# A change to a kernel

A Trainium2 kernel in Tile for eight cores. Each change is traced through the code before it is run; then its result is given, and at the end why.

## The inputs

From the reference program:

~~~python
kernel_name = 'mk_xattn_ffn_d1_seqx_r8_8ed88a'
~~~

The reference program's inputs, by name, type and shape, before any split over the cores:

~~~text
x: bfloat16 [8, 56, 128]
ctx_1024: bfloat16 [8, 1500, 128]
L0_xattn_Wq: bfloat16 [128, 1024]
L0_xattn_Wkv: bfloat16 [128, 2048]
L0_xattn_Wo: bfloat16 [1024, 128]
L0_xattn_g_in: bfloat16 [128]
L0_xattn_g_out: bfloat16 [128]
L0_xattn_null_kv: bfloat16 [2, 64]
L0_ffn_w_gate: bfloat16 [512, 128]
L0_ffn_w_up: bfloat16 [512, 128]
L0_ffn_w_down: bfloat16 [128, 512]
~~~

## The kernel

This version passes the check below. Lines that stand in the diff are not repeated here, as marked.

~~~python
# ... lines 1 to 307 stand in the diff
~~~

## The check

Each version is built for the chip and then run in the instruction-level simulator with its race detector on. The run must end, and the outputs must be finite and agree with the reference within bounds. A version can fail by a data race, a semaphore race, a deadlock, NaN or inf, wrong values, a read of memory that it has not written, or a refusal by the build. The simulator fills memory that was never written with NaN and refuses most reads of bytes that still belong to an earlier tile. Tile gives a tile its slot at its first write; tiles of one tag take their slots in the order in which the code first writes them, while other ready work may be reordered; a deadlock over slots is found when the kernel is built.

## Change 1, to the kernel above

~~~diff
--- before.py
+++ after.py
@@ -1,307 +1,424 @@
-import numpy as np
-import ml_dtypes
 import concourse.bass as bass
 from concourse import mybir
+from concourse.masks import make_identity
 BF = mybir.dt.bfloat16
+F16 = mybir.dt.float16
 F32 = mybir.dt.float32
 ALU = mybir.AluOpType
 ACTF = mybir.ActivationFunctionType
 AX = mybir.AxisListType
-MAGIC = 12582912.0
+ET = mybir.EngineType
 N = 56
 R = 896
-SPLIT = 512
+CUT = 512
+ORDER = (1, 2, 3, 4, 5, 0)
+ROUND16 = 1536.0
+DMIN = 1e-5 * (1e-5 ** 0.5)
 def input_shard_spec():
     b = ("core_a", "core_b", "hbm")
     return {"x": (b, None, None), "ctx_1024": (b, None, None)}
-def _consts():
-    c = np.zeros((128, 1544), np.float32)
-    c[:, 0:128] = np.eye(128)
-    for g in range(7):
-        for p in range(128):
-            c[p, 128 + g * 56 + (g * 128 + p) % 56] = 1.0
-    for t in range(8):
-        for p in range(128):
-            c[p, 520 + t * 16 + 2 * t + p // 64] = 1.0
-    for r in range(896):
-        c[r // 56, 648 + r] = 1.0
-    return c.astype(ml_dtypes.bfloat16)
 def kernel(tc, ins, outs):
     nc = tc.nc
-    out = outs[0]
+    with tc.sbuf_pool(name="sb", bufs=1) as sb, tc.psum_pool(name="ps", bufs=1) as ps:
+        with tc.manual_schedule(engines={ET.PE, ET.DVE, ET.Activation, ET.Pool, ET.SP}):
+            _body(tc, nc, sb, ps, ins, outs[0])
+def _body(tc, nc, sb, ps, ins, out):
+    pe, dve, act, pool, sp = nc.tensor, nc.vector, nc.scalar, nc.gpsimd, nc.sync
     x, ctx = ins["x"], ins["ctx_1024"]
-    cst = nc.inline_tensor(_consts(), name="cst_tab")
-    with tc.sbuf_pool(name="sb", bufs=1) as sb, tc.psum_pool(name="ps", bufs=1) as ps:
-        def T(shape, dt, name):
-            return sb.tile(shape, dt, name=name)
-        xs = T([N, 128], BF, "xs")
-        nc.sync.dma_start(out=xs[:], in_=x[0, :, :])
-        consts = T([128, 1544], BF, "consts")
-        nc.scalar.dma_start(out=consts[:], in_=cst[:, :])
-        ident = consts[:, 0:128]
-        wk = T([128, 1024], BF, "wk")
-        nc.sync.dma_start(out=wk[:], in_=ins["L0_xattn_Wkv"][:, 0:1024])
-        ctxs = T([128, 12, 128], BF, "ctxs")
-        nc.scalar.dma_start(out=ctxs[0:125], in_=ctx[0].rearrange("(p t) d -> p t d", t=12))
-        wq = T([128, 1024], BF, "wq")
-        nc.sync.dma_start(out=wq[:], in_=ins["L0_xattn_Wq"][:, :])
-        nk2 = T([128, 2], BF, "nk2")
-        gin = T([128, 1], BF, "gin")
-        with nc.allow_non_contiguous_dma(reason="small"):
-            nc.gpsimd.dma_start(out=gin[:], in_=ins["L0_xattn_g_in"].rearrange("(p o) -> p o", o=1))
-            nc.gpsimd.dma_start(out=nk2[0:64], in_=ins["L0_xattn_null_kv"].rearrange("j p -> p j"))
-            nc.gpsimd.dma_start(out=nk2[64:128], in_=ins["L0_xattn_null_kv"].rearrange("j p -> p j"))
-        wv = T([128, 1024], BF, "wv")
-        nc.sync.dma_start(out=wv[:], in_=ins["L0_xattn_Wkv"][:, 1024:2048])
-        wo = T([128, 8, 128], BF, "wo")
-        nc.scalar.dma_start(out=wo[:], in_=ins["L0_xattn_Wo"].rearrange("(t p) d -> p t d", p=128))
-        wf = T([128, 3, 512], BF, "wf")
-        nc.sync.dma_start(out=wf[:, 0, :], in_=ins["L0_ffn_w_gate"].rearrange("(p j) d -> p (j d)", j=4))
-        nc.scalar.dma_start(out=wf[:, 1, :], in_=ins["L0_ffn_w_up"].rearrange("(p j) d -> p (j d)", j=4))
-        nc.sync.dma_start(out=wf[:, 2, :], in_=ins["L0_ffn_w_down"][:, :])
-        gout = T([N, 128], BF, "gout")
-        nc.scalar.dma_start(out=gout[:], in_=ins["L0_xattn_g_out"][None, :].broadcast_to([N, 128]))
-        mhalf = T([128, 1], F32, "mhalf")
-        nc.gpsimd.memset(mhalf[:], -0.5)
-        onesf = T([128, 128], F32, "onesf")
-        nc.gpsimd.memset(onesf[:], 1.0)
-        def rsqrt(dst, src):
-            nc.gpsimd.tensor_tensor(dst, src, mhalf[0:N], op=ALU.pow)
-        def stats(src, nm):
-            st = T([N, 6], F32, nm + "st")
-            nc.vector.bn_stats(st[:], src)
-            mv = T([N, 2], F32, nm + "mv")
-            nc.vector.bn_aggr(mv[:], st[:])
-            return mv
-        mx = T([N, 1], F32, "mx")
-        nc.vector.reduce_max(mx[:], xs[:], axis=AX.X)
-        mv = stats(xs[:], "l1")
-        dd = T([N, 1], F32, "dd")
-        nc.vector.tensor_tensor(dd[:], mx[:], mv[:, 0:1], op=ALU.subtract)
-        nc.vector.tensor_scalar(dd[:], dd[:], dd[:], 1e-5, op0=ALU.mult, op1=ALU.mult)
-        nc.vector.tensor_tensor(dd[:], dd[:], mv[:, 1:2], op=ALU.add)
-        rs1 = T([N, 1], F32, "rs1")
-        rsqrt(rs1[:], dd[:])
-        yb = T([N, 128], BF, "yb")
-        nc.vector.tensor_scalar(yb[:], xs[:], mv[:, 0:1], rs1[:], op0=ALU.subtract, op1=ALU.mult)
-        psS = [ps.tile([128, 2, 512], F32, name=f"psS{i}") for i in range(2)]
-        psA = [ps.tile([128, 512], F32, name=f"psA{i}") for i in range(3)]
-        psM = ps.tile([128, 512], F32, name="psM")
-        def bank_bf(t):
-            return t.bitcast(BF)
-        wkT = T([128, 8, 128], BF, "wkT")
-        tb = psA[0][:].bitcast(BF)
-        for t in range(8):
-            nc.tensor.transpose(tb[:, t * 128:(t + 1) * 128], wk[:, t * 128:(t + 1) * 128], ident)
-        nc.vector.tensor_copy(wkT[:].rearrange("p t d -> p (t d)"), tb[:, 0:1024])
-        ctxT = T([128, 12, 128], BF, "ctxT")
-        nc.gpsimd.memset(ctxT[:, :, 125:128], 0.0)
-        ctxa = T([128, 12, 130], BF, "ctxa")
-        nc.gpsimd.memset(ctxa[:, :, 128:129], 1.0)
-        nc.gpsimd.memset(ctxa[96:128, 0, 0:128], 0.0)
-        nc.vector.tensor_copy(ctxa[:, 0, 129:130], ident[:, 125:126])
-        nc.vector.tensor_copy(ctxa[0:125, :, 0:128], ctxs[0:125])
-        for hlf, bank in ((0, psA[1]), (1, psA[2])):
-            tb = bank[:].bitcast(BF)
-            for t in range(6):
-                nc.tensor.transpose(tb[:, t * 128:t * 128 + 125], ctxs[0:125, hlf * 6 + t, :], ident[0:125, 0:125])
-            nc.vector.tensor_copy(ctxT[:, hlf * 6:hlf * 6 + 6, 0:125],
-                                  tb[:, 0:768].rearrange("p (t k) -> p t k", k=128)[:, :, 0:125])
-        tb = psM[:].bitcast(BF)
-        nc.tensor.transpose(tb[:, 0:N], yb[:], ident[0:N, 0:N])
-        ginf = T([128, 1], F32, "ginf")
-        nc.vector.tensor_copy(ginf[:], gin[:])
-        yT = T([128, N], BF, "yT")
-        nc.vector.tensor_scalar(yT[:], tb[:, 0:N], ginf[:], None, op0=ALU.mult)
-        qps = psS[0]
-        for t in range(8):
-            nc.tensor.matmul(qps[:, 0, t * 56:(t + 1) * 56], lhsT=wq[:, t * 128:(t + 1) * 128], rhs=yT[:],
-                             start=True, stop=True)
-        qbd = T([128, 8, 2, 56], BF, "qbd")
-        nc.gpsimd.memset(qbd[0:64, :, 1, :], 0.0)
-        nc.gpsimd.memset(qbd[64:128, :, 0, :], 0.0)
-        qv = qps[:, 0, 0:448].rearrange("p (t n) -> p t n", n=56)
-        nc.vector.tensor_copy(qbd[0:64, :, 0, :], qv[0:64])
-        nc.scalar.copy(qbd[64:128, :, 1, :], qv[64:128])
-        qflat = qbd[:].rearrange("p t j n -> p (t j n)")
-        k0c = T([128, 128], BF, "k0c")
-        nc.gpsimd.memset(k0c[:], 0.0)
-        nc.vector.tensor_copy(k0c[:, 125:126], nk2[:, 0:1])
-        qp = T([128, R], BF, "qp")
-        qpp = psS[1]
-        for t in range(8):
-            nc.tensor.matmul(qpp[:, t // 4, (t % 4) * 112:(t % 4 + 1) * 112], lhsT=wkT[:, t, :],
-                             rhs=qflat[:, t * 112:(t + 1) * 112], start=True, stop=True)
-        nc.vector.tensor_copy(qp[:, 0:448], qpp[:, 0, 0:448])
-        nc.scalar.copy(qp[:, 448:896], qpp[:, 1, 0:448])
-        sums = T([128, 3], F32, "sums")
-        junk = T([128, 512], BF, "junk")
+    Wq, Wkv, Wo = ins["L0_xattn_Wq"], ins["L0_xattn_Wkv"], ins["L0_xattn_Wo"]
+    nkv = ins["L0_xattn_null_kv"]
+    def T(shape, dt, name):
+        return sb.tile(shape, dt, name=name)
+    xs = T([N, 128], BF, "xs")
+    gB = T([N, 128], BF, "gB")
+    goB = T([N, 128], BF, "goB")
+    wq = T([128, 1024], BF, "wq")
+    wk = T([128, 1024], BF, "wk")
+    wv = T([128, 1024], BF, "wv")
+    wo = T([128, 8, 128], BF, "wo")
+    ctxs = T([128, 12, 128], BF, "ctxs")
+    wf = T([128, 3, 512], BF, "wf")
+    cview = ctx[0].rearrange("(p t) d -> p t d", t=12)
+    H1 = 640
+    sp.dma_start(out=xs[:], in_=x[0, :, :])
+    act.dma_start(out=gB[:], in_=ins["L0_xattn_g_in"][None, :].broadcast_to([N, 128]))
+    sp.dma_start(out=wq[:, 0:H1], in_=Wq[:, 0:H1])
+    act.dma_start(out=wk[:, 0:H1], in_=Wkv[:, 0:H1])
+    sp.dma_start(out=ctxs[0:125, 0:6, :], in_=cview[:, 0:6, :])
+    act.dma_start(out=ctxs[0:125, 6:12, :], in_=cview[:, 6:12, :])
+    sp.dma_start(out=wq[:, H1:1024], in_=Wq[:, H1:1024])
+    act.dma_start(out=wk[:, H1:1024], in_=Wkv[:, H1:1024])
+    act.preload_act_table(ACTF.Exp)
+    sp.dma_start(out=wv[:], in_=Wkv[:, 1024:2048])
+    sp.dma_start(out=wo[:], in_=Wo.rearrange("(t p) d -> p t d", p=128))
+    sp.dma_start(out=wf[:, 0, :], in_=ins["L0_ffn_w_gate"].rearrange("(p j) d -> p (j d)", j=4))
+    sp.dma_start(out=wf[:, 1, :], in_=ins["L0_ffn_w_up"].rearrange("(p j) d -> p (j d)", j=4))
+    sp.dma_start(out=wf[:, 2, :], in_=ins["L0_ffn_w_down"][:, :])
+    sp.dma_start(out=goB[:], in_=ins["L0_xattn_g_out"][None, :].broadcast_to([N, 128]))
+    warm = T([128, 512], BF, "warm")
+    dve.memset(warm[:], 0.0)
+    ident = T([128, 128], BF, "ident")
+    make_identity(nc, ident[:])
+    k0c = T([128, 128], BF, "k0c")
+    pool.memset(k0c[:], 0.0)
+    nvB = T([128, 128], BF, "nvB")
+    with nc.allow_non_contiguous_dma(reason="64 element column"):
+        pool.dma_start(out=k0c[0:64, 125:126], in_=nkv[0, :].rearrange("(p o) -> p o", o=1))
+        pool.dma_start(out=k0c[64:128, 125:126], in_=nkv[0, :].rearrange("(p o) -> p o", o=1))
+    for j in range(2):
+        pool.dma_start(out=nvB[:, j * 64:(j + 1) * 64], in_=nkv[1:2, :].broadcast_to([128, 64]))
+    mhalf = T([128, 1], F32, "mhalf")
+    pool.memset(mhalf[:], -0.5)
+    onesf = T([128, 128], F32, "onesf")
+    pool.memset(onesf[:], 1.0)
+    qbd = T([128, 8, 2, 56], BF, "qbd")
+    pool.memset(qbd[0:64, :, 1, :], 0.0)
+    pool.memset(qbd[64:128, :, 0, :], 0.0)
+    ctxT = T([128, 12, 128], BF, "ctxT")
+    pool.memset(ctxT[:, :, 125:128], 0.0)
+    ctxa = T([128, 12, 130], BF, "ctxa")
+    pool.memset(ctxa[:, :, 128:130], 1.0)
+    pool.memset(ctxa[96:128, 0, 0:128], 0.0)
+    hT = T([128, 64], BF, "hT")
+    pool.memset(hT[:], 0.0)
+    sc = T([128, 8], F32, "sc")
+    pool.memset(sc[:], 1.0)
+    OT = [T([128, 296], BF, f"OT{i}") for i in range(2)]
+    for o_ in OT:
+        pool.memset(o_[:, 224:296], 0.0)
+    ident16 = T([128, 128], F16, "ident16")
+    psS = [ps.tile([128, 2, 512], F32, name=f"psS{i}") for i in range(2)]
+    psA = [ps.tile([128, 512], F32, name=f"psA{i}") for i in range(3)]
+    psM = ps.tile([128, 512], F32, name="psM")
+    bM, bA = psM[:].bitcast(BF), [a[:].bitcast(BF) for a in psA]
+    def warmup(n, w=512):
+        for _ in range(n):
+            pe.matmul(psS[1][:, 1, 0:w], lhsT=warm[:, 0:128], rhs=warm[:, 0:w], start=True, stop=True)
+    def stats(src, nm):
+        st = T([N, 6], F32, nm + "st")
+        dve.bn_stats(st[:], src)
+        return st
+    def aggr(st, nm):
+        mv = T([N, 2], F32, nm + "mv")
+        dve.bn_aggr(mv[:], st[:])
+        return mv
+    warmup(5)
+    st1 = stats(xs[:], "l1")
+    mx = T([N, 1], F32, "mx")
+    dve.reduce_max(mx[:], xs[:], axis=AX.X)
+    mv1 = aggr(st1, "l1")
+    xg = T([N, 128], BF, "xg")
+    dve.scalar_tensor_tensor(xg[:], xs[:], mv1[:, 0:1], gB[:], op0=ALU.subtract, op1=ALU.mult)
+    dd = T([N, 1], F32, "dd")
+    dve.tensor_tensor(dd[:], mx[:], mv1[:, 0:1], op=ALU.subtract)
+    pe.transpose(bM[:, 0:N], xg[:], ident[0:N, 0:N])
+    xT = T([128, N], BF, "xT")
+    act.copy(xT[:], bM[:, 0:N])
+    e1 = T([N, 1], F32, "e1")
+    dve.tensor_scalar(e1[:], dd[:], dd[:], 1e-5, op0=ALU.mult, op1=ALU.mult)
+    v1 = T([N, 1], F32, "v1")
+    dve.tensor_tensor(v1[:], e1[:], mv1[:, 1:2], op=ALU.add)
+    rs1 = T([N, 1], F32, "rs1")
+    pool.tensor_tensor(rs1[:], v1[:], mhalf[0:N], op=ALU.pow)
+    def q_mm(t, bank):
+        pe.matmul(bank, lhsT=wq[:, t * 128:(t + 1) * 128], rhs=xT[:], start=True, stop=True)
+    for t in range(5):
+        q_mm(t, psS[0][:, 0, t * 56:(t + 1) * 56])
+    qv = psS[0][:, 0, 0:280].rearrange("p (t n) -> p t n", n=56)
+    act.copy(qbd[0:64, 0:5, 0, :], qv[0:64])
+    act.copy(qbd[64:128, 0:5, 1, :], qv[64:128])
+    wkT = T([128, 8, 128], BF, "wkT")
+    for t in range(5):
+        pe.transpose(bA[0][:, t * 128:(t + 1) * 128], wk[:, t * 128:(t + 1) * 128], ident[:])
+    dve.tensor_copy(wkT[:, 0:5, :].rearrange("p t d -> p (t d)"), bA[0][:, 0:640])
+    diag = T([N, N], F32, "diag")
+    dve.tensor_scalar(diag[:], ident[0:N, 0:N], rs1[:], None, op0=ALU.mult)
+    pe.matmul(psM[:, 128:128 + N], lhsT=onesf[0:N, :], rhs=diag[:], start=True, stop=True)
+    rsB = T([128, N], F32, "rsB")
+    dve.tensor_copy(rsB[:], psM[:, 128:128 + N])
+    for t in range(6):
+        pe.transpose(bA[1][:, t * 128:t * 128 + 125], ctxs[0:125, t, :], ident[0:125, 0:125])
+    act.copy(ctxT[:, 0:6, 0:125], bA[1][:, 0:768].rearrange("p (t k) -> p t k", k=128)[:, :, 0:125])
+    qflat = qbd[:].rearrange("p t j n -> p (t j n)")
+    def qp_mm(t, dst, a=0, b=112):
+        pe.matmul(dst, lhsT=wkT[:, t, :], rhs=qflat[:, t * 112 + a:t * 112 + b], start=True, stop=True)
+    qp = T([128, R], BF, "qp")
+    def qp_evac(c0, c1, src):
+        c = c0
+        while c < c1:
+            e = min(c1, (c // 56 + 1) * 56) if c % 56 else c + ((c1 - c) // 56) * 56
+            if e == c:
+                e = c1
+            o = c % 56
+            w = e - c
+            if w > 56:
+                dve.tensor_tensor(qp[:, c:e].rearrange("p (h n) -> p h n", n=56),
+                                  src[:, c - c0:e - c0].rearrange("p (h n) -> p h n", n=56),
+                                  rsB[:].unsqueeze(1).broadcast_to([128, w // 56, 56]), op=ALU.mult)
+            else:
+                dve.tensor_tensor(qp[:, c:e], src[:, c - c0:e - c0], rsB[:, o:o + w], op=ALU.mult)
+            c = e
+    for t in range(4):
+        qp_mm(t, psS[1][:, 0, t * 112:(t + 1) * 112])
+    qp_mm(4, psS[1][:, 0, 448:512], 0, 64)
+    qp_evac(0, CUT, psS[1][:, 0, :])
+    for t in range(6):
+        pe.transpose(bA[2][:, t * 128:t * 128 + 125], ctxs[0:125, 6 + t, :], ident[0:125, 0:125])
+    dve.tensor_copy(ctxT[:, 6:12, 0:125], bA[2][:, 0:768].rearrange("p (t k) -> p t k", k=128)[:, :, 0:125])
+    dve.tensor_copy(ctxa[:, 0, 129:130], ident[:, 125:126])
+    dve.tensor_copy(ctxa[0:125, 0:6, 0:128], ctxs[0:125, 0:6, :])
+    dve.tensor_copy(ctxa[0:125, 6:12, 0:128], ctxs[0:125, 6:12, :])
+    P = T([128, 12, R], BF, "P")
+    qs = T([128, R], BF, "qs")
+    lrec = T([128, 7], F32, "lrec")
+    p0n = T([128, 7], F32, "p0n")
+    an = T([128, 7, 128], BF, "an")
+    nvp = T([128, 7, 128], BF, "nvp")
+    atT = T([128, R], BF, "atT")
+    def acc(g):
+        if g < 3:
+            return psA[0][:, g * 130:(g + 1) * 130]
+        if g == 3:
+            return psA[1][:, 0:130]
+        return psA[2][:, (g - 4) * 130:(g - 3) * 130]
+    steps = [(0, tp) for tp in ORDER] + [(1, tp) for tp in ORDER]
+    rng = ((0, CUT, (0, 1, 2, 3)), (CUT, R, (4, 5, 6)))
+    def scores(i):
+        part, tp = steps[i]
+        c0, c1, _ = rng[part]
+        S = psS[i % 2]
+        for k in range(2):
+            t = 2 * tp + k
+            pe.matmul(S[:, k, 0:c1 - c0], lhsT=ctxT[:, t, :], rhs=qp[:, c0:c1], start=True, stop=(t > 0))
+            if t == 0:
+                pe.matmul(S[:, k, 0:c1 - c0], lhsT=k0c[:], rhs=qs[:, c0:c1], start=False, stop=True)
+        act.activation(P[:, 2 * tp:2 * tp + 2, c0:c1], S[:, :, 0:c1 - c0], ACTF.Exp, scale=0.125)
+    def attend(i):
+        part, tp = steps[i]
+        _, _, gs = rng[part]
+        for k in range(2):
+            t = 2 * tp + k
+            kk = 126 if t == 0 else 125
+            cc = 130 if t == 0 else 129
+            for g in gs:
+                first = (tp == ORDER[0] and k == 0 and g in (0, 3, 4))
+                pe.matmul(acc(g)[:, 0:cc], lhsT=P[0:kk, t, g * 128:(g + 1) * 128], rhs=ctxa[0:kk, t, 0:cc],
+                          start=first, stop=(tp == ORDER[-1] and k == 1), skip_group_check=True)
+    def normalise(gs, engs):
+        g0, n = gs[0], len(gs)
+        a = acc(g0)
+        if n > 1:
+            bank = psA[0] if g0 == 0 else psA[2]
+            v = bank[:, 0:n * 130].rearrange("p (g c) -> p g c", c=130)
+            dve.reciprocal(lrec[:, g0:g0 + n], v[:, :, 128])
+        else:
+            dve.reciprocal(lrec[:, g0:g0 + 1], a[:, 128:129])
+        for g, e in zip(gs, engs):
+            if e is dve:
+                dve.tensor_scalar(an[:, g, :], acc(g)[:, 0:128], lrec[:, g:g + 1], None, op0=ALU.mult)
+            else:
+                act.activation(an[:, g, :], acc(g)[:, 0:128], ACTF.Copy, scale=lrec[:, g:g + 1])
+        for g in gs:
+            dve.tensor_scalar(p0n[:, g:g + 1], acc(g)[:, 129:130], lrec[:, g:g + 1], None, op0=ALU.mult)
+    def nulls(gs):
+        for g in gs:
+            dve.tensor_scalar(nvp[:, g, :], nvB[:], p0n[:, g:g + 1], None, op0=ALU.mult)
+    def flip(gs, engs):
+        for i, g in enumerate(gs):
+            pe.transpose(bM[:, i * 128:(i + 1) * 128], an[:, g, :], ident[:])
+        w = len(gs) * 128
+        c0 = gs[0] * 128
+        if len(engs) == 1:
+            dve.tensor_copy(atT[:, c0:c0 + w], bM[:, 0:w])
+        else:
+            h = w * 2 // 3 // 2 * 2
+            dve.tensor_copy(atT[:, c0:c0 + h], bM[:, 0:h])
+            act.copy(atT[:, c0 + h:c0 + w], bM[:, h:w])
+    def heads(half, bank):
+        base = half * 448
+        for t in range(half * 4, half * 4 + 4):
+            c = t * 112
+            pe.matmul(bank[:, c - base:c - base + 112], lhsT=wv[:, t * 128:(t + 1) * 128], rhs=atT[:, c:c + 112],
+                      start=(t == half * 4), stop=False, skip_group_check=True)
+        for g in range(7):
+            a, b = max(g * 128, base), min((g + 1) * 128, base + 448)
+            if a < b:
+                pe.matmul(bank[:, a - base:b - base], lhsT=nvp[:, g, :], rhs=ident[:, a - g * 128:b - g * 128],
+                          start=False, stop=True, skip_group_check=True)
+        ov = bank[:, 0:448].rearrange("p (t j n) -> p t j n", j=2, n=56)
+        dst = OT[half][:, 0:224].rearrange("p (t n) -> p t n", n=56)
+        dve.tensor_copy(dst[0:64], ov[0:64, :, 0, :])
+        (dve.tensor_copy if half == 0 else act.copy)(dst[64:128], ov[64:128, :, 1, :])
+    o128 = psA[0][:, 0:128]
+    def project(half):
+        for t in range(half * 4, half * 4 + 4):
+            pe.matmul(o128, lhsT=OT[half][:, (t % 4) * 56:(t % 4) * 56 + 128], rhs=wo[:, t, :], start=(t == 0), stop=(t == 7))
+    sums = T([128, 3], F32, "sums")
+    junk = T([128, 512], BF, "junk")
+    wmean = T([128, 3], F32, "wmean")
+    thr = T([128, 6], F32, "thr")
+    wt = T([128, 3, 512], BF, "wt")
+    wtT = T([128, 3, 512], BF, "wtT")
+    def ffn_mean():
         for m in range(3):
-            nc.vector.tensor_reduce(sums[:, m:m + 1], wf[:, m, :], axis=AX.X, op=ALU.add, apply_absolute_value=True)
-        tot = psA[2]
-        nc.tensor.matmul(tot[:, 256:259], lhsT=onesf[:], rhs=sums[:], start=True, stop=True)
-        wmean = T([128, 3], F32, "wmean")
-        nc.vector.tensor_scalar(wmean[:], tot[:, 256:259], 1.0 / 65536.0, 1e-5, op0=ALU.mult, op1=ALU.max)
-        thr = T([128, 6], F32, "thr")
-        nc.vector.tensor_scalar(thr[:, 0:3], wmean[:], 0.5, None, op0=ALU.mult)
-        nc.vector.tensor_scalar(thr[:, 3:6], wmean[:], -0.5, None, op0=ALU.mult)
-        wt = T([128, 3, 512], BF, "wt")
-        for m in range(3):
-            nc.vector.tensor_scalar(junk[:], wf[:, m, :], thr[:, 3 + m:4 + m], None, op0=ALU.is_lt)
-            nc.vector.scalar_tensor_tensor(wt[:, m, :], wf[:, m, :], thr[:, m:m + 1], junk[:], op0=ALU.is_gt,
-                                           op1=ALU.subtract)
-        wtT = T([128, 3, 512], BF, "wtT")
-        def ffn_transposes(m):
-            tb = psM[:].bitcast(BF)
-            for j in range(4):
-                src = wt[:, m, j * 128:(j + 1) * 128] if m < 2 else \
-                    wt[:, 2, :].rearrange("p (q j) -> p j q", j=4)[:, j, :]
-                nc.tensor.transpose(tb[:, j * 128:(j + 1) * 128], src, ident)
-            nc.vector.tensor_copy(wtT[:, m, :], tb[:, 0:512])
-        wvT = T([128, 8, 128], BF, "wvT")
-        tb = psM[:].bitcast(BF)
-        for t in range(8):
-            nc.tensor.transpose(tb[:, t * 128:(t + 1) * 128], wv[:, t * 128:(t + 1) * 128], ident)
-        nc.vector.tensor_copy(wvT[:].rearrange("p t d -> p (t d)"), tb[:, 0:1024])
-        wp = T([128, 2, 8, 128], BF, "wp")
-        for q2 in range(2):
-            for par, bank in ((0, psM), (1, psA[2])):
-                for i in range(4):
-                    t = q2 * 4 + i
-                    nc.tensor.matmul(bank[:, i * 128:(i + 1) * 128], lhsT=wvT[par * 64:par * 64 + 64, t, :],
-                                     rhs=wo[par * 64:par * 64 + 64, t, :], start=True, stop=True)
-                nc.vector.tensor_copy(wp[:, par, q2 * 4:q2 * 4 + 4, :].rearrange("p h d -> p (h d)"), bank[:])
-        nvf = T([128, 1], F32, "nvf")
-        nc.vector.tensor_copy(nvf[:], nk2[:, 1:2])
-        nvb = T([128, 8, 16], BF, "nvb")
-        nc.vector.tensor_scalar(nvb[:].rearrange("p t c -> p (t c)"), consts[:, 520:648], nvf[:], None, op0=ALU.mult)
-        for t in range(8):
-            nc.tensor.matmul(psM[0:16, 0:128], lhsT=nvb[:, t, :], rhs=wo[:, t, :], start=(t == 0), stop=(t == 7))
-        nvw = T([16, 128], BF, "nvw")
-        nc.vector.tensor_copy(nvw[:], psM[0:16, 0:128])
-        nvg = T([128, 7, 128], BF, "nvg")
-        for c, (a, b) in enumerate(((0, 4), (4, 7))):
-            for g in range(a, b):
-                nc.tensor.matmul(psM[:, (g - a) * 128:(g - a + 1) * 128], lhsT=consts[0:16, 648 + g * 128:648 + (g + 1) * 128],
-                                 rhs=nvw[:], start=True, stop=True)
-            nc.vector.tensor_copy(nvg[:, a:b, :].rearrange("p g d -> p (g d)"), psM[:, 0:(b - a) * 128])
-        for m in range(3):
-            ffn_transposes(m)
-        P = T([128, 12, R], BF, "P")
-        atT = T([128, R], BF, "atT")
-        lrec = T([128, 7], F32, "lrec")
-        an = T([128, 7, 128], BF, "an")
-        ep = T([128, 7, 56], BF, "ep")
-        def acc(g):
-            if g < 3:
-                return psA[0][:, g * 130:(g + 1) * 130]
-            if g == 3:
-                return psA[1][:, 0:130]
-            return psA[2][:, (g - 4) * 130:(g - 3) * 130]
-        for part, (c0, c1, gs) in enumerate(((0, 512, (0, 1, 2, 3)), (512, 896, (4, 5, 6)))):
-            w = c1 - c0
-            for tp in range(6):
-                S = psS[tp % 2]
-                for k in range(2):
-                    t = 2 * tp + k
-                    nc.tensor.matmul(S[:, k, 0:w], lhsT=ctxT[:, t, :], rhs=qp[:, c0:c1], start=True, stop=(t > 0))
-                    if t == 0:
-                        nc.tensor.matmul(S[:, k, 0:w], lhsT=k0c[:], rhs=qflat[:, c0:c1], start=False, stop=True)
-                nc.scalar.activation(P[:, 2 * tp:2 * tp + 2, c0:c1], S[:, :, 0:w], ACTF.Exp, scale=0.125)
-                for k in range(2):
-                    t = 2 * tp + k
-                    kk = 126 if t == 0 else 125
-                    for g in gs:
-                        first = (t == 0 and g in (0, 3, 4))
-                        a = acc(g)
-                        nc.tensor.matmul(a if t == 0 else a[:, 0:129], lhsT=P[0:kk, t, g * 128:(g + 1) * 128],
-                                         rhs=ctxa[0:kk, t, 0:(130 if t == 0 else 129)],
-                                         start=first, stop=(t == 11), skip_group_check=True)
-            for g in gs:
-                a = acc(g)
-                nc.vector.reciprocal(lrec[:, g:g + 1], a[:, 128:129])
-                nc.vector.tensor_scalar(an[:, g, :], a[:, 0:128], lrec[:, g:g + 1], None, op0=ALU.mult)
-                nc.vector.tensor_scalar(ep[:, g, :], consts[:, 128 + g * 56:128 + (g + 1) * 56], a[:, 129:130],
-                                        lrec[:, g:g + 1], op0=ALU.mult, op1=ALU.mult)
-            tb = psM[:].bitcast(BF)
-            for g in gs:
-                nc.tensor.transpose(tb[:, (g - gs[0]) * 128:(g - gs[0] + 1) * 128], an[:, g, :], ident)
-            nc.vector.tensor_copy(atT[:, c0:c1], tb[:, 0:w])
-        o = psA[1][0:N, 256:384]
-        for h in range(16):
-            nc.tensor.matmul(o, lhsT=atT[:, h * 56:(h + 1) * 56], rhs=wp[:, h % 2, h // 2, :], start=(h == 0), stop=False)
-        for g in range(7):
-            nc.tensor.matmul(o, lhsT=ep[:, g, :], rhs=nvg[:, g, :], start=False, stop=(g == 6))
-        om = T([N, 1], F32, "om")
-        nc.vector.reduce_max(om[:], o, axis=AX.X)
-        mv2 = stats(o, "l2")
-        e2 = T([N, 1], F32, "e2")
-        nc.vector.tensor_scalar(e2[:], om[:], om[:], 1e-5, op0=ALU.mult, op1=ALU.mult)
-        nc.vector.tensor_tensor(e2[:], e2[:], mv2[:, 1:2], op=ALU.add)
-        rs2 = T([N, 1], F32, "rs2")
-        rsqrt(rs2[:], e2[:])
-        sg = T([N, 1], F32, "sg")
-        nc.vector.tensor_scalar(sg[:], om[:], 0.0, -2.0, op0=ALU.is_lt, op1=ALU.mult)
-        nc.vector.tensor_scalar(sg[:], sg[:], 1.0, rs2[:], op0=ALU.add, op1=ALU.mult)
-        z = T([N, 128], F32, "z")
-        nc.vector.tensor_scalar(z[:], o, mv2[:, 0:1], sg[:], op0=ALU.subtract, op1=ALU.mult)
-        nc.vector.tensor_tensor(z[:], z[:], gout[:], op=ALU.mult)
-        nc.vector.tensor_tensor(z[:], z[:], xs[:], op=ALU.add)
-        mv3 = stats(z[:], "l3")
-        rs3 = T([N, 1], F32, "rs3")
-        v3 = T([N, 1], F32, "v3")
-        nc.vector.tensor_scalar(v3[:], mv3[:, 1:2], 1e-5, None, op0=ALU.add)
-        rsqrt(rs3[:], v3[:])
-        hn = T([N, 128], F32, "hn")
-        nc.vector.tensor_scalar(hn[:], z[:], mv3[:, 0:1], rs3[:], op0=ALU.subtract, op1=ALU.mult)
-        am = T([N, 1], F32, "am")
-        nc.vector.tensor_reduce(am[:], hn[:], axis=AX.X, op=ALU.max, apply_absolute_value=True)
-        nc.vector.tensor_scalar(am[:], am[:], 1e-5, 1.0 / 127.0, op0=ALU.max, op1=ALU.mult)
-        ia = T([N, 1], F32, "ia")
-        nc.vector.reciprocal(ia[:], am[:])
-        nc.vector.tensor_scalar(hn[:], hn[:], ia[:], MAGIC, op0=ALU.mult, op1=ALU.add)
-        hq = T([N, 128], BF, "hq")
-        nc.vector.tensor_scalar(hq[:], hn[:], -MAGIC, 127.0, op0=ALU.add, op1=ALU.min)
-        tb = psM[:].bitcast(BF)
-        nc.tensor.transpose(tb[:, 0:N], hq[:], ident[0:N, 0:N])
-        hT = T([128, N], BF, "hT")
-        nc.vector.tensor_copy(hT[:], tb[:, 0:N])
-        G = psS[0][0:N, 0, :]
-        U = psS[0][0:N, 1, :]
-        nc.tensor.matmul(G, lhsT=hT[:], rhs=wtT[:, 0, :], start=True, stop=True)
-        nc.tensor.matmul(U, lhsT=hT[:], rhs=wtT[:, 1, :], start=True, stop=True)
-        cg = T([N, 1], F32, "cg")
-        nc.vector.tensor_scalar(cg[:], am[:], wmean[0:N, 0:1], 0.5, op0=ALU.mult, op1=ALU.mult)
-        cu = T([N, 1], F32, "cu")
-        nc.vector.tensor_scalar(cu[:], am[:], wmean[0:N, 1:2], cg[:], op0=ALU.mult, op1=ALU.mult)
-        th = T([N, 512], F32, "th")
-        nc.scalar.activation(th[:], G, ACTF.Tanh, scale=cg[:])
-        nc.vector.scalar_tensor_tensor(th[:], th[:], 1.0, G, op0=ALU.add, op1=ALU.mult)
-        pr = T([N, 512], F32, "pr")
-        nc.vector.scalar_tensor_tensor(pr[:], th[:], cu[:], U, op0=ALU.mult, op1=ALU.mult)
-        am2 = T([N, 1], F32, "am2")
-        nc.vector.tensor_reduce(am2[:], pr[:], axis=AX.X, op=ALU.max, apply_absolute_value=True)
-        nc.vector.tensor_scalar(am2[:], am2[:], 1e-5, 1.0 / 127.0, op0=ALU.max, op1=ALU.mult)
-        ia2 = T([N, 1], F32, "ia2")
-        nc.vector.reciprocal(ia2[:], am2[:])
-        nc.vector.tensor_scalar(pr[:], pr[:], ia2[:], MAGIC, op0=ALU.mult, op1=ALU.add)
-        pq = T([N, 512], BF, "pq")
-        nc.vector.tensor_scalar(pq[:], pr[:], -MAGIC, 127.0, op0=ALU.add, op1=ALU.min)
-        tb = psM[:].bitcast(BF)
+            dve.tensor_reduce(sums[:, m:m + 1], wf[:, m, :], axis=AX.X, op=ALU.add, apply_absolute_value=True)
+        pe.matmul(psM[:, 300:303], lhsT=onesf[:], rhs=sums[:], start=True, stop=True)
+        dve.tensor_scalar(wmean[:], psM[:, 300:303], 1.0 / 65536.0, 1e-5, op0=ALU.mult, op1=ALU.max)
+        dve.tensor_scalar(thr[:, 0:3], wmean[:], 0.5, None, op0=ALU.mult)
+        dve.tensor_scalar(thr[:, 3:6], wmean[:], -0.5, None, op0=ALU.mult)
+    def ffn_tern(m):
+        dve.tensor_scalar(junk[:], wf[:, m, :], thr[:, 3 + m:4 + m], None, op0=ALU.is_lt)
+        dve.scalar_tensor_tensor(wt[:, m, :], wf[:, m, :], thr[:, m:m + 1], junk[:], op0=ALU.is_gt, op1=ALU.subtract)
+    def ffn_flip(m, bank, eng):
         for j in range(4):
-            nc.tensor.transpose(tb[:, j * 56:(j + 1) * 56], pq[:, j * 128:(j + 1) * 128], ident[0:N, 0:N])
-        pT = T([128, 4, N], BF, "pT")
-        nc.vector.tensor_copy(pT[:].rearrange("p j n -> p (j n)"), tb[:, 0:224])
-        D = psA[0][0:N, 0:128]
-        for j in range(4):
-            nc.tensor.matmul(D, lhsT=pT[:, j, :], rhs=wtT[:, 2, j * 128:(j + 1) * 128], start=(j == 0), stop=(j == 3))
-        cd = T([N, 1], F32, "cd")
-        nc.vector.tensor_scalar(cd[:], am2[:], wmean[0:N, 2:3], None, op0=ALU.mult)
-        yo = T([N, 128], BF, "yo")
-        nc.vector.scalar_tensor_tensor(yo[:], D, cd[:], z[:], op0=ALU.mult, op1=ALU.add)
-        every = T([N, 8, 128], BF, "every")
-        with tc.collective(replica_groups=[list(range(8))], shared_outs=[every[:]], sems=1) as cc:
-            (recv,) = cc.sems
-            inc = cc.remote_dma_broadcast_einops(every[:], yo[:], remote_sem=recv, repeat="R p f -> S p R f")
-            cc.wait_inc(recv, 16, acquire=[every[:]])
-        nc.sync.dma_start(out=out.rearrange("b t d -> t b d"), in_=every[:])
+            src = wt[:, m, j * 128:(j + 1) * 128] if m < 2 else wt[:, 2, :].rearrange("p (q j) -> p j q", j=4)[:, j, :]
+            pe.transpose(bank[:, j * 128:(j + 1) * 128], src, ident[:])
+        eng(wtT[:, m, :], bank[:, 0:512])
+    scores(0)
+    scores(1)
+    for t in range(5, 8):
+        q_mm(t, psM[:, 0:168][:, (t - 5) * 56:(t - 4) * 56])
+    qv2 = psM[:, 0:168].rearrange("p (t n) -> p t n", n=56)
+    dve.tensor_copy(qbd[0:64, 5:8, 0, :], qv2[0:64])
+    dve.tensor_copy(qbd[64:128, 5:8, 1, :], qv2[64:128])
+    for t in range(5, 8):
+        pe.transpose(bM[:, 512 + (t - 5) * 128:512 + (t - 4) * 128], wk[:, t * 128:(t + 1) * 128], ident[:])
+    dve.tensor_copy(wkT[:, 5:8, :].rearrange("p t d -> p (t d)"), bM[:, 512:896])
+    pool.tensor_tensor(qs[:].rearrange("p (h n) -> p h n", n=56), qbd[:].rearrange("p t j n -> p (t j) n"),
+                       rsB[:].unsqueeze(1).broadcast_to([128, 16, 56]), op=ALU.mult)
+    attend(0)
+    scores(2)
+    qp_mm(4, psA[2][:, 0:48], 64, 112)
+    for t in range(5, 8):
+        qp_mm(t, psA[2][:, 48 + (t - 5) * 112:48 + (t - 4) * 112])
+    qp_evac(CUT, R, psA[2][:, 0:384])
+    attend(1)
+    scores(3)
+    ffn_mean()
+    for i in range(2, 6):
+        attend(i)
+        scores(i + 2)
+        if i < 5:
+            ffn_tern(i - 2)
+    normalise((0, 1, 2), (dve, dve, dve))
+    normalise((3,), (dve,))
+    nulls((0, 1, 2, 3))
+    attend(6)
+    scores(8)
+    flip((0, 1, 2, 3), (dve,))
+    attend(7)
+    scores(9)
+    heads(0, psA[0])
+    attend(8)
+    scores(10)
+    attend(9)
+    scores(11)
+    project(0)
+    attend(10)
+    attend(11)
+    normalise((4, 5, 6), (dve, act, dve))
+    flip((4, 5, 6), (dve, act))
+    nulls((4, 5, 6))
+    heads(1, psA[1])
+    project(1)
+    o = psA[0][0:N, 0:128]
+    dve.tensor_copy(ident16[:], ident[:])
+    om = T([N, 1], F32, "om")
+    dve.reduce_max(om[:], o, axis=AX.X)
+    st2 = stats(o, "l2")
+    ffn_flip(0, bA[2], act.copy)
+    ffn_flip(1, bM, act.copy)
+    e2 = T([N, 1], F32, "e2")
+    dve.tensor_scalar(e2[:], om[:], om[:], 1e-5, op0=ALU.mult, op1=ALU.mult)
+    mv2 = aggr(st2, "l2")
+    v2 = T([N, 1], F32, "v2")
+    dve.tensor_tensor(v2[:], e2[:], mv2[:, 1:2], op=ALU.add)
+    rs2 = T([N, 1], F32, "rs2")
+    pool.tensor_tensor(rs2[:], v2[:], mhalf[0:N], op=ALU.pow)
+    s2 = T([N, 1], F32, "s2")
+    dve.tensor_scalar(s2[:], om[:], 0.0, 2.0, op0=ALU.is_ge, op1=ALU.mult)
+    gs = T([N, 128], F32, "gs")
+    dve.scalar_tensor_tensor(gs[:], goB[:], s2[:], goB[:], op0=ALU.mult, op1=ALU.subtract)
+    og = T([N, 128], F32, "og")
+    ogs = T([N, 1], F32, "ogs")
+    dve.scalar_tensor_tensor(og[:], o, mv2[:, 0:1], gs[:], op0=ALU.subtract, op1=ALU.mult, accum_out=ogs[:])
+    ogm = T([N, 1], F32, "ogm")
+    dve.tensor_scalar(ogm[:], ogs[:], 1.0 / 128.0, None, op0=ALU.mult)
+    xc = T([N, 128], F32, "xc")
+    dve.tensor_scalar(xc[:], xs[:], mv1[:, 0:1], None, op0=ALU.subtract)
+    ogc = T([N, 128], F32, "ogc")
+    dve.tensor_scalar(ogc[:], og[:], ogm[:], None, op0=ALU.subtract)
+    zc = T([N, 128], F32, "zc")
+    dve.scalar_tensor_tensor(zc[:], ogc[:], rs2[:], xc[:], op0=ALU.mult, op1=ALU.add)
+    dmax = T([N, 1], F32, "dmax")
+    dve.tensor_reduce(dmax[:], zc[:], axis=AX.X, op=ALU.max, apply_absolute_value=True)
+    sq = T([N, 128], F32, "sq")
+    ss = T([N, 1], F32, "ss")
+    act.activation(sq[:], zc[:], ACTF.Square, accum_out=ss[:])
+    v3 = T([N, 1], F32, "v3")
+    pool.tensor_scalar(v3[:], ss[:], 1.0 / 128.0, 1e-5, op0=ALU.mult, op1=ALU.add)
+    rs3 = T([N, 1], F32, "rs3")
+    pool.tensor_tensor(rs3[:], v3[:], mhalf[0:N], op=ALU.pow)
+    am0 = T([N, 1], F32, "am0")
+    dve.tensor_scalar(am0[:], dmax[:], DMIN, 1.0 / 127.0, op0=ALU.max, op1=ALU.mult)
+    r1 = T([N, 1], F32, "r1")
+    dve.reciprocal(r1[:], am0[:])
+    hq = T([N, 128], F16, "hq")
+    dve.tensor_scalar(hq[:], zc[:], r1[:], ROUND16, op0=ALU.mult, op1=ALU.add)
+    h16 = psA[1][:].bitcast(F16)
+    pe.transpose(h16[:, 0:N], hq[:], ident16[0:N, 0:N])
+    dve.tensor_scalar(hT[:, 0:N], h16[:, 0:N], -ROUND16, 127.0, op0=ALU.add, op1=ALU.min)
+    GU = psS[0]
+    for hf in range(2):
+        pe.matmul(GU[hf * 64:hf * 64 + 64, 0, 0:256], lhsT=hT[:], rhs=wtT[:, 0, hf * 256:hf * 256 + 256],
+                  start=True, stop=True, skip_group_check=True)
+    for hf in range(2):
+        pe.matmul(GU[hf * 64:hf * 64 + 64, 1, 0:256], lhsT=hT[:], rhs=wtT[:, 1, hf * 256:hf * 256 + 256],
+                  start=True, stop=True, skip_group_check=True)
+    am = T([N, 1], F32, "am")
+    dve.tensor_tensor(am[:], am0[:], rs3[:], op=ALU.mult)
+    for hf in range(2):
+        dve.tensor_scalar(sc[hf * 64:hf * 64 + N, 0:1], am[:], wmean[0:N, 0:1], 0.5, op0=ALU.mult, op1=ALU.mult)
+    cu = T([N, 1], F32, "cu")
+    dve.tensor_tensor(cu[:], am[:], wmean[0:N, 1:2], op=ALU.mult)
+    for hf in range(2):
+        dve.tensor_tensor(sc[hf * 64:hf * 64 + N, 1:2], sc[0:N, 0:1], cu[:], op=ALU.mult)
+    z = T([N, 128], F32, "z")
+    dve.scalar_tensor_tensor(z[:], og[:], rs2[:], xs[:], op0=ALU.mult, op1=ALU.add)
+    th = T([128, 256], F32, "th")
+    act.activation(th[:], GU[:, 0, 0:256], ACTF.Tanh, scale=sc[:, 0:1])
+    ffn_flip(2, bA[2], act.copy)
+    Z = T([128, 256], F32, "Z")
+    dve.scalar_tensor_tensor(Z[:], th[:], 1.0, GU[:, 0, 0:256], op0=ALU.add, op1=ALU.mult)
+    pr = T([128, 256], F32, "pr")
+    dve.scalar_tensor_tensor(pr[:], Z[:], sc[:, 1:2], GU[:, 1, 0:256], op0=ALU.mult, op1=ALU.mult)
+    am2 = T([128, 1], F32, "am2")
+    dve.tensor_reduce(am2[:], pr[:], axis=AX.X, op=ALU.max, apply_absolute_value=True)
+    am3 = T([128, 1], F32, "am3")
+    for hf in range(2):
+        dve.tensor_tensor(am3[hf * 64:hf * 64 + 64], am2[0:64], am2[64:128], op=ALU.max)
+    dve.tensor_scalar(am3[:], am3[:], 1e-5, 1.0 / 127.0, op0=ALU.max, op1=ALU.mult)
+    r2 = T([128, 1], F32, "r2")
+    dve.reciprocal(r2[:], am3[:])
+    pq = T([128, 256], F16, "pq")
+    dve.tensor_scalar(pq[:], pr[:], r2[:], ROUND16, op0=ALU.mult, op1=ALU.add)
+    cd = T([N, 1], F32, "cd")
+    dve.tensor_tensor(cd[:], am3[0:N], wmean[0:N, 2:3], op=ALU.mult)
+    p16 = psM[:].bitcast(F16)
+    for j in range(2):
+        pe.transpose(p16[:, j * 128:(j + 1) * 128], pq[:, j * 128:(j + 1) * 128], ident16[:])
+    pT = T([128, 2, 128], BF, "pT")
+    dve.tensor_scalar(pT[:].rearrange("p j n -> p (j n)"), p16[:, 0:256], -ROUND16, 127.0, op0=ALU.add, op1=ALU.min)
+    D = psA[1][0:64, 256:384]
+    for k in range(4):
+        hf, j = k // 2, k % 2
+        pe.matmul(D, lhsT=pT[:, j, hf * 64:hf * 64 + 64], rhs=wtT[:, 2, k * 128:(k + 1) * 128],
+                  start=(k == 0), stop=(k == 3))
+    yo = T([N, 128], BF, "yo")
+    dve.scalar_tensor_tensor(yo[:], psA[1][0:N, 256:384], cd[:], z[:], op0=ALU.mult, op1=ALU.add)
+    every = T([N, 8, 128], BF, "every")
+    with tc.collective(replica_groups=[list(range(8))], shared_outs=[every[:]], sems=1) as cc:
+        (recv,) = cc.sems
+        cc.remote_dma_broadcast_einops(every[:], yo[:], remote_sem=recv, repeat="R p f -> S p R f")
+        cc.wait_inc(recv, 16, acquire=[every[:]])
+    sp.dma_start(out=out.rearrange("b t d -> t b d"), in_=every[:])
~~~

### Trace

1. The diff in order.
 - Setup: numpy tables and `inline_tensor` go. `make_identity`, F16, `ORDER`, `ROUND16` and `manual_schedule` over five engines arrive.
 - Loads: `gB`, `goB`, split `wq`/`wk`/`ctxs`, and null key/value into `k0c`/`nvB`.
 - Q path: unnormalised `xg`; `rs1` is spread by a matmul into `rsB` and applied at the `qp`/`qs` evacuations.
 - Attention: step list, `psS[i % 2]`, banks `psA[0..2]` and `psM`.
 - Output: `heads`, `project`, `nulls` replace the fused `wp`/`nvg`.
 - FFN: ternary weights between steps, float16 rounding, gate/up on partitions 0:64 and 64:128.
 - Collective: unchanged in form.

2. PSUM space. Two `psS` tiles of 4096 bytes per partition take four banks, three `psA` take three and `psM` takes one: eight of eight. Every SBUF tile has its own name, so no slot is reused. Each engine follows written order and each dependency points backwards in that order, so no slot or queue cycle forms.

3. Do `qp` pieces and `rsB` columns line up? `qp_evac(0, 512)`: c=0 gives e=504 (nine heads), then c=504 gives e=512, o=0, w=8. `qp_evac(512, 896)`: c%56=8, e=560, `rsB[:, 8:56]`, w=48; then 560 to 896, six heads, from source columns 48:384. Tiles 0 to 3 fill 0:448, tile 4 gives 64 then 48 columns, and tiles 5 to 7 fill 48:384 of `psA[2]`. All line up.

4. Are q and wk tiles 5 to 7 written before use? `q_mm` writes `psM[:, 0:168]` and DVE copies into `qbd[..., 5:8, ...]`. The transposes land in `bM[:, 512:896]`, bytes 1024:1792, copied to `wkT[:, 5:8]`. Only then come `qs` and the late `qp_mm`. The first reader of `qs` is `scores(5)`, later in the trace. The zero halves of `qbd` come from Pool memsets. Closed.

5. Score ring. `scores(0)` uses `psS[0]`, `scores(1)` `psS[1]`; `scores(2)` overwrites `psS[0]` after Exp 0, which `attend(0)` already needed. Middle: `attend(5)`, then `scores(7)`. Last: `attend(9)`, `scores(11)`, `attend(10)`, `attend(11)`. `scores(6)` starts columns 512:896, evacuated after `scores(2)`. No step is skipped or repeated.

6. Does starting at tp=1 break column 129? `first` holds at tp=1, k=0 for g 0, 3, 4. The Trainium skill's PSUM page says a first matmul clears the written bits of the whole bank on the quadrants touched, so g=1, 2, 5, 6 overwrite without a start. Column 129 is untouched until t=0, where `cc = 130` finds its bit clear and overwrites with the null probability selected by `ident[:, 125:126]`. The later t=1 writes only 129 columns. `kk = 126` includes the null row, whose `ctxa[.., 0:128]` is zero. Sound.

7. Bank reuse. `psA[0]` holds wk transposes, then accumulators 0 to 2, then `heads(0)`, then `o128`; each earlier reader precedes its next writer in trace order. `o128` starts at t=0, stops at t=7, with no other start in that bank between. `psA[2]` goes from `qp` to part-1 accumulators at `attend(6)`, then `ffn_flip`. ACT and DVE both read `psA[2]` in `normalise` and `psM` in `flip`; these are tracked tiles and no critical section surrounds them, so same-bank pairs of engines are serialised.

8. Head and null arithmetic. `heads(0)` covers 0:448, g=3 adding `ident[:, 0:64]`; `heads(1)` covers 448:896, g=3 adding `ident[:, 64:128]`. `nvp` for 0..3 precedes `heads(0)`, for 4..6 precedes `heads(1)`. `OT` slices end at 168+128=296, and 224:296 were zeroed. Rows of `o128` past 55 are never read.

9. Norms. `gs = goB * s2 - goB` is ±goB, matching the old sign. `(og-ogm)*rs2 + xs-mean(xs)` equals z minus its mean; `am0*rs3` restores the old scale. `DMIN` is the floor divided by the largest rs3. Rounding adds 1536; values stay in 1409 to 1663, where float16 spacing is 1, so the transpose carries exact integers.

10. FFN padding. `hT` columns 56:64 are zero, so both 64-row halves of `GU` are fully written. `sc` was set to 1.0, so padding rows give tanh(0) and zero, not NaN. Half hf holds chunks 2hf and 2hf+1; the down loop's k=2hf+j picks `pT[:, j, hf*64:...]` and `wtT` chunk k. Consistent. Gate/up outputs start at partitions 0 and 64, legal column tiles.

11. Legality of `dve.tensor_tensor(am3[...], am2[0:64], am2[64:128], op=ALU.max)`. Two SBUF inputs start at partitions 0 and 64. The skill's VectorE page says such an instruction can hang with a later one, and that the compiler back end refuses a `tensor_tensor` with differing starts (NCC_IBIR297). Hang first: the second op writes from quadrant 2 after quadrant 0, so it is held; the next `tensor_scalar` writes from quadrant 0 after 2, so it is held too. Tile also inserts waits for exactly this shape outside critical sections. The hang closes.

12. The refusal stays partly open. Tile handles the shape as a supported instruction and adds waits for it, which points to acceptance by the builder; the printed lines do not show whether that back-end verifier judges this build. Other operands: Pool touches only SBUF, DVE takes at most one PSUM tensor per instruction, and 2-byte PSUM writes are transposes only.

13. Tail. `yo` is written by DVE before the broadcast; `wait_inc(recv, 16, acquire=[every[:]])` precedes the output DMA, with one semaphore and one increment source kind as before.

14. Weighing. No certain data, order or value fault was found. The riskiest new access is the `am2[0:64]`/`am2[64:128]` pair; the held-instruction rule and Tile's waits close its hang, leaving a build refusal as the main residual risk. The forecast is a pass.

Verdict before the run: it passes the check (chance of passing: 70 in 100).

### Result

The version passed the check.

## Why change 1 passed

A near version read memory that it had not written, or went out of bounds:

~~~text
concourse.bass_interp.WorkerFailure: Worker process crashed during simulation: 1 (exit code 1), 2 (exit code 1), 3 (exit code 1), 4 (exit code 1), 5 (exit code 1), 6 (exit code 1), 7 (exit code 1), 8 (exit code 1)
Worker 1 raised RuntimeError: Attempt to read data for sbuf tensor OT_156 (id: 26) accessed memory that's partially uninitialized
(The other workers' errors are in this exception's `raised`, and on stderr.)
~~~

From that version to this one:

~~~diff
--- before.py
+++ after.py
@@ -84,6 +84,7 @@
     sc = T([128, 8], F32, "sc")
     pool.memset(sc[:], 1.0)
-    OT = T([128, 8 * 56 + 72], BF, "OT")
-    pool.memset(OT[:, 448:520], 0.0)
+    OT = [T([128, 296], BF, f"OT{i}") for i in range(2)]
+    for o_ in OT:
+        pool.memset(o_[:, 224:296], 0.0)
     ident16 = T([128, 128], F16, "ident16")
     psS = [ps.tile([128, 2, 512], F32, name=f"psS{i}") for i in range(2)]
@@ -246,5 +247,5 @@
                           start=False, stop=True, skip_group_check=True)
         ov = bank[:, 0:448].rearrange("p (t j n) -> p t j n", j=2, n=56)
-        dst = OT[:, half * 224:half * 224 + 224].rearrange("p (t n) -> p t n", n=56)
+        dst = OT[half][:, 0:224].rearrange("p (t n) -> p t n", n=56)
         dve.tensor_copy(dst[0:64], ov[0:64, :, 0, :])
         (dve.tensor_copy if half == 0 else act.copy)(dst[64:128], ov[64:128, :, 1, :])
@@ -252,5 +253,5 @@
     def project(half):
         for t in range(half * 4, half * 4 + 4):
-            pe.matmul(o128, lhsT=OT[:, t * 56:t * 56 + 128], rhs=wo[:, t, :], start=(t == 0), stop=(t == 7))
+            pe.matmul(o128, lhsT=OT[half][:, (t % 4) * 56:(t % 4) * 56 + 128], rhs=wo[:, t, :], start=(t == 0), stop=(t == 7))
     sums = T([128, 3], F32, "sums")
     junk = T([128, 512], BF, "junk")
@@ -311,5 +312,4 @@
     attend(8)
     scores(10)
-    project_half_ready = True
     attend(9)
     scores(11)
~~~

The easiest place to break was the 128-column weight window in `project`. Each `lhsT` takes 56 real columns plus 72 further ones, and every column must have been written.

In this version `OT[half]` holds 296 columns. `heads(half, bank)` fills 0:224, and `pool.memset(o_[:, 224:296], 0.0)` fills the rest. `(t % 4) * 56` is at most 168, so the last window is 168:296, all written.

The near version had one `OT` of 520 columns with only 448:520 zeroed. Its `project(0)` runs before `heads(1, psA[1])`, so columns 224:448 were then unwritten. At t=2 the window was 112:240, running 16 columns into them; at t=3 it was 168:296, running 72 in. The message "sbuf tensor OT_156 ... partially uninitialized" names the tensor; that t=2 was the first such read is likely, since no instruction is named.

The deciding rule, that unwritten bytes may as a rule not be read, comes from the check and the message. The surplus columns only feed rows of `o128` from 56 up, and `o = psA[0][0:N, 0:128]` leaves those out.

The trace in hindsight. The forecast was right. Step 8 decided it: slices "end at 168+128=296, and 224:296 were zeroed", with rows past 55 unread; step 7 puts `heads(0)` before `o128`, the use.

Step 7's order, "`psA[0]` holds wk transposes, then accumulators 0 to 2, then `heads(0)`, then `o128`; each earlier reader precedes its next writer", recounts correctly. 

Step 12 rested on a guess about the builder. The pass settles that this build and simulator accept the `am2[0:64]`, `am2[64:128]` pair. It does not settle the chip: the VectorE page has the compiler back end refuse differing start partitions with NCC_IBIR297; whether the build here runs that verifier is not shown.

To carry over. When a matmul window is wider than the data it needs and a consumer is moved ahead of a later producer, compute each window's last column and check that every column was written by that point.
